# A change to a kernel

A Trainium2 kernel in raw Bass for eight cores. Each change is traced through the code before it is run; then its result is given, and at the end why.

## The inputs

From the reference program:

~~~python
kernel_name = 'mk_seq_preln_d1_jaxref_2048_8db6a9'
def setup_inputs(seed: int = 0):
    np.random.seed(seed)
    _w = jnp.asarray
    def _L0_attn_setup():
        import jax, jax.numpy as jnp
        import numpy as np
        HIDDEN = 2048
        NUM_HEADS = 16
        NUM_KV_HEADS = 16
        QK_NOPE = 128
        QK_ROPE = 64
        HEAD_DIM = QK_NOPE + QK_ROPE
        V_HEAD = 128
        KV_LORA = 512
        Q_LORA = 1536
        EPS = 1e-06
        def rmsnorm(x, w):
            var = jnp.mean(x * x, axis=-1, keepdims=True)
            return x * jax.lax.rsqrt(var + EPS) * w
        key = jax.random.key(seed)
        ks = jax.random.split(key, 8)
        s = lambda fan_in: 1.0 / np.sqrt(fan_in)
        return {'hidden_states': jax.random.normal(ks[0], (2, 2048, HIDDEN), jnp.float32), 'q_a_w': jax.random.normal(ks[1], (HIDDEN, Q_LORA), jnp.float32) * s(HIDDEN), 'q_a_ln_w': jnp.ones((Q_LORA,), jnp.float32), 'q_b_w': jax.random.normal(ks[2], (Q_LORA, NUM_HEADS * HEAD_DIM), jnp.float32) * s(Q_LORA), 'kv_a_w': jax.random.normal(ks[3], (HIDDEN, KV_LORA + NUM_KV_HEADS * QK_ROPE), jnp.float32) * s(HIDDEN), 'kv_a_ln_w': jnp.ones((KV_LORA,), jnp.float32), 'kv_b_w': jax.random.normal(ks[4], (KV_LORA, NUM_KV_HEADS * (QK_NOPE + V_HEAD)), jnp.float32) * s(KV_LORA), 'o_w': jax.random.normal(ks[5], (NUM_HEADS * V_HEAD, HIDDEN), jnp.float32) * s(NUM_HEADS * V_HEAD)}
    _L0_attn_in = _L0_attn_setup()
    def _L0_ffn_setup():
        import jax, jax.numpy as jnp
        import numpy as np
        TOPK = 2
        key = jax.random.key(seed)
        ks = jax.random.split(key, 6)
        B, T, H, S, r, ad = (2, 4096, 2048, 32, 16, 32)
        h = jax.random.normal(ks[0], (B, T, H), dtype=jnp.float32)
        Wr = jax.random.normal(ks[1], (S, H), dtype=jnp.float32) * 0.02
        U = jax.random.normal(ks[2], (S, H, r), dtype=jnp.float32) * 0.02
        V = jax.random.normal(ks[3], (S, r, H), dtype=jnp.float32) * 0.02
        attr = jax.random.normal(ks[4], (S, ad), dtype=jnp.float32) * 0.02
        Wa = jax.random.normal(ks[5], (1, ad), dtype=jnp.float32) * 0.02
        return {'h': h, 'Wr': Wr, 'U': U, 'V': V, 'attr': attr, 'Wa': Wa}
    _L0_ffn_in = _L0_ffn_setup()
    _d = {
        "L0_attn_hidden_states": _L0_attn_in["hidden_states"],
        "L0_attn_q_a_w": _L0_attn_in["q_a_w"],
        "L0_attn_q_a_ln_w": _L0_attn_in["q_a_ln_w"],
        "L0_attn_q_b_w": _L0_attn_in["q_b_w"],
        "L0_attn_kv_a_w": _L0_attn_in["kv_a_w"],
        "L0_attn_kv_a_ln_w": _L0_attn_in["kv_a_ln_w"],
        "L0_attn_kv_b_w": _L0_attn_in["kv_b_w"],
        "L0_attn_o_w": _L0_attn_in["o_w"],
        "L0_ffn_Wr": _L0_ffn_in["Wr"],
        "L0_ffn_U": _L0_ffn_in["U"],
        "L0_ffn_V": _L0_ffn_in["V"],
        "L0_ffn_attr": _L0_ffn_in["attr"],
        "L0_ffn_Wa": _L0_ffn_in["Wa"],
    }
    _x0 = _d["L0_attn_hidden_states"]
    _d["L0_attn_hidden_states"] = jax.random.normal(jax.random.fold_in(jax.random.key(seed), 1), (8, 2048, 2048), dtype=_x0.dtype)
    del _x0
    return _d
~~~

## The kernel

This version passes the check below. Parts that the changes do not touch are left out, as marked.

~~~python
import math
import contextlib
import numpy as np
import ml_dtypes
import concourse.bass as bass
import concourse.mybir as mybir
from concourse.bass_utils import run_bass_kernel_spmd
F32 = mybir.dt.float32
BF16 = mybir.dt.bfloat16
AX = mybir.AxisListType.X
ALU = mybir.AluOpType
ACT = mybir.ActivationFunctionType
T = 2048
D = 2048
NH = 16
DN = 128
DR = 64
DV = 128
QL = 1536
KL = 512
NE = 32
RK = 16
NTC = T // 128
SCALE = float(np.float32(1.0) / np.sqrt(np.float32(DN + DR)))
O_ID = 0
# ... lines 26 to 52 stand in the diff
P_VA = 50176
P_WR = 88576
P_AT = 25600
P_H2 = 66560
P_H2T = 68608
P_Z = 72704
P_ZT = 73728
# ... lines 60 to 70 stand in the diff
F_MX = 4560
F_T4 = 4562
# ... lines 73 to 76 left out
F_NB = 4575
F_RZ = 4577
NF = 4592
NX = 5
NA = 4
# ... lines 82 to 91 stand in the diff
        "at_st1", "at_st2", "o_pe", "x2_ev", "at_in0",
        "at_in1", "at_in2", "at_in3", "xr_in0", "xr_in1", "xr_in2", "xr_in3",
        "xr_in4", "out_st0", "out_st1", "out_st2", "out_st3", "out_st4",
# ... lines 95 to 102 stand in the diff
        return big.rearrange("p (f t) -> p f t", t=stride)[:, :, 0:w]
    pad = stride - w
    big = arena[:, base - pad: base - pad + n * stride]
    return big.rearrange("p (f t) -> p f t", t=stride)[:, :, pad:stride]
# ... lines 107 to 110 left out
def proj_groups(h):
    pair = (h + 1) // 2
    qr = [("qr", pair, t) for t in ((0, 1) if h % 2 else (2, 3))] if pair < NH // 2 else []
    if h == 0:
        qr = [("qr", 0, t) for t in range(4)]
    kn = [("kn", h, t) for t in range(4)]
    qn = [("qn", h, t) for t in range(4)]
    v = [("v", h, t) for t in range(4)]
    nk, nq = [("nk", h, 0)], [("nq", h, 0)]
    order = kn + qn[:1] + nk + qn[1:] + qr + v[:1] + nq + v[1:]
# ... lines 121 to 128 left out
def fill_table(h):
# ... lines 130 to 138 left out
    done = spent = 0
    at = 0
    for n in range(LAST_FILL + 1):
        spent += own[n]
        goal = total * (n + 1) / (LAST_FILL + 1)
        while todo and (spent + done < goal or n == LAST_FILL):
            num, kind, whose, part, size, ns = todo[0]
# ... lines 146 to 155 left out
NQ_STEP = [next(n for n in range(NS) for p in FILL[h][n] if p[1] == "nq" and p[5] == p[6])
           if h + 1 < NH else None for h in range(NH)]
def ow_at(k):
    return A_OW + 2048 * k if k < 12 else 33792 + 2048 * (k - 12)
# ... lines 160 to 167 stand in the diff
    ow = nc.dram_tensor("ow", [NH * DV, D], F32, kind="ExternalInput").ap()
    wrt = nc.dram_tensor("wrt", [128, 16 * NE], F32, kind="ExternalInput").ap()
    ua = nc.dram_tensor("ua", [128, 16 * NE * RK], F32, kind="ExternalInput").ap()
    va = nc.dram_tensor("va", [128, 4 * D], F32, kind="ExternalInput").ap()
# ... lines 172 to 176 left out
    kr_spill = nc.dram_tensor("kr_spill", [NH * DR, T], BF16, kind="Internal").ap()
    attn_spill = nc.dram_tensor("attn_spill", [T, NH * DV], BF16, kind="Internal").ap()
# ... lines 179 to 182 left out
    with contextlib.ExitStack() as es:
        AB = es.enter_context(nc.sbuf_tensor("AB", [128, NB], BF16))
        AF = es.enter_context(nc.sbuf_tensor("AF", [128, NF], F32))
        PS = es.enter_context(nc.psum_tensor("PS", [128, 4096], F32))
        S = {n: es.enter_context(nc.semaphore(n)) for n in SEMS}
        def B(off, w, p0=0, p1=128):
            return AB[p0:p1, off:off + w]
        def F(off, w, p0=0, p1=128):
            return AF[p0:p1, off:off + w]
        def PB(b, o=0, w=512, p0=0, p1=128):
# ... lines 193 to 198 stand in the diff
            return XRING[c % NX][:, 512 * g:512 * g + 512]
        def PBH(b, o=0, w=1024):
            return PS[:, 512 * b:512 * b + 512].bitcast(BF16)[:, o:o + w]
        def ST(i):
            return AF[:, F_ST + i: F_ST + i + 1]
# ... lines 204 to 207 left out
        def sync_program(e):
            e.dma_start(B(O_ID, 128), ident_h).then_inc(S["const"], 16)
            e.dma_start(B(O_KEEP, 128), keep_h).then_inc(S["const"], 16)
# ... lines 211 to 229 stand in the diff
                    sync_load_kr(e, h + 1)
                for qg in range(4):
                    n = 4 * h + qg
                    e.wait_ge(S["at_ev"], n + 1)
                    dst = attn_spill[512 * qg:512 * qg + 512, 128 * h:128 * (h + 1)].rearrange(
# ... lines 235 to 237 left out
            for b in range(NAT):
                e.wait_ge(S[f"at_st{b}"], 16 * len(range(b, 4 * NH, NAT)))
# ... lines 240 to 254 left out
                        sync_load_x(e, c + NX)
            for b in range(NX):
# ... lines 257 to 262 stand in the diff
            dst = B(P_AT + 2048 * (c % NA), 2048).rearrange("p (f t) -> p f t", t=128)
            e.dma_start_transpose(dst, attn_spill[128 * c:128 * (c + 1), :]).then_inc(
                S[f"at_in{c % NA}"], 16)
        def sync_load_x(e, c):
            e.dma_start(XRING[c % NX], x[128 * c:128 * (c + 1), :]).then_inc(
                S[f"xr_in{c % NX}"], 16)
# ... lines 269 to 283 stand in the diff
                    S["wow"], 16)
            for h in range(NH):
                if h + 2 < NH:
                    e.wait_ge(S["pj_pe"], G_BASE[h + 1])
                    pool_load_head(e, h + 2)
                if h == NH - 1:
                    e.wait_ge(S["pj_pe"], G_BASE[NH])
                    for k in range(12, 16):
                        e.dma_start(B(ow_at(k), 2048), ow[128 * k:128 * (k + 1), :]).then_inc(
                            S["wow"], 16)
                    e.dma_start(B(P_WR, 512), wrt).then_inc(S["wffn"], 16)
                    for k in range(2):
                        e.dma_start(B(P_UA + 4096 * k, 4096),
                                    ua[:, 4096 * k:4096 * (k + 1)]).then_inc(S["wffn"], 16)
                    for k in range(2):
                        e.dma_start(B(P_VA + 4096 * k, 4096),
                                    va[:, 4096 * k:4096 * (k + 1)]).then_inc(S["wffn"], 16)
                for n, (qg, j, r) in enumerate(STEPS):
                    if j >= 4 * qg:
                        st = NS * h + n
                        e.wait_ge(S["exp_act"], st + 1)
# ... lines 305 to 368 stand in the diff
            for h in range(NH):
                for n in range(NS):
                    st = NS * h + n
                    if st + 1 < NS * NH:
# ... lines 373 to 378 left out
            e.wait_ge(S["wow"], 256)
            e.wait_ge(S["at_ev"], 4 * NH)
            for i in range(NTC + 3):
                pe_out_step(e, i)
        def pe_out_step(e, i):
            if i < NTC:
                e.wait_ge(S[f"at_in{i % NA}"], 16 * (i // NA + 1))
            if i == 1:
                e.wait_ge(S["wffn"], 16 * 5)
# ... lines 388 to 440 left out
        def pe_proj(e, num, kind, whose, part, first, end, size):
            bank = 6 + num % 2
            b = whose % 2
            if first == 0:
                if num >= 2:
                    e.wait_ge(S["pj_ev"], num - 1)
                if kind in ("kn", "v"):
                    e.wait_ge(S[f"wkv{b}"], 16 * (whose // 2 + 1))
                elif kind == "qn":
                    e.wait_ge(S[f"wq{b}"], 16 * (whose // 2 + 1))
                elif kind == "qr":
                    e.wait_ge(S[f"wr{b}"], 16 * (whose // 2 + 1))
                else:
# ... lines 454 to 470 stand in the diff
                else:
                    rope, t = divmod(k, 4)
                    ones = O_ONE + 32 * (1 + b) if rope and kind == "nq" else O_ONE
                    m = e.matmul(PB(bank, 0, 512, 32 * t, 32 * t + 32), B(ones, 32),
# ... lines 475 to 478 left out
        def pe_scores(e, st):
# ... lines 480 to 482 left out
            if n == 0:
                e.wait_ge(S["pj_ev"], place(h, "nq") + 1)
# ... lines 485 to 490 left out
            e.matmul(PB(st % 2, o, w), B(A_KR + 2048 * b + 128 * j, 128),
                     B(A_QR + 2048 * ((h // 2) % 2) + q0, w), start=False, stop=True,
                     skip_group_check=True).then_inc(S["s_pe"], 1)
        def pe_pv(e, st):
# ... lines 495 to 498 left out
            if n == 0:
                e.wait_ge(S["pj_ev"], G_BASE[h + 1])
# ... lines 501 to 504 left out
            order = [*range(r + 1, 4), r] if masked else range(4)
            opened = set()
            for i in order:
                if masked and i == r:
                    e.wait_ge(S["mask_rdy"], 16 * h + j + 1)
                m = e.matmul(PB(2 + 2 * (gen % 2) + i // 2, 129 * (i % 2), 129),
                             B(p + 128 * i, 128), B(A_V + 2112 * (h % 2) + 132 * j, 129),
                             start=(j == 0 and i // 2 not in opened), stop=False,
# ... lines 513 to 592 stand in the diff
                    for num, kind, whose, part, _, end, size in FILL[h][n]:
                        if end == size:
                            dve_proj(e, num, kind, whose, part)
# ... lines 596 to 598 left out
                        dve_gen(e, st - 1)
# ... lines 600 to 605 stand in the diff
                    if g == 0:
                        e.wait_ge(S[f"xr_in{i % NX}"], 16 * (i // NX + 1))
                    e.wait_ge(S["o_pe"], 4 * i + g + 1)
                    e.tensor_add(XR(i, g), PB((4 * i + g) % 3), XR(i, g)).then_inc(S["x2_ev"], 1)
                if i >= 3:
                    c = i - 3
                    e.wait_ge(S["out_pe"], 4 * c + g + 1)
                    e.scalar_tensor_tensor(XR(c, g), PB(3), ST(S_F0 + c % 3), XR(c, g),
                                           ALU.mult, ALU.add).then_inc(S["out_ev"], 1)
                if i < NTC:
                    e.drain()
                    e.bn_stats(F(F_BN + 6 * g, 6), XR(i, g))
            if i < NTC:
                e.drain()
                e.bn_aggr(F(F_ST + S_MEAN, 2), F(F_BN, 24))
                e.drain()
                e.tensor_scalar(ST(S_VARR), ST(S_VAR), 1e-5, None, ALU.add).then_inc(
# ... lines 623 to 628 left out
            if 1 <= i <= NTC:
# ... lines 630 to 646 left out
                e.scalar_tensor_tensor(ga, em, 1.0, F(F_AWB, 32), ALU.mult, ALU.mult,
                                       accum_out=ST(S_GA))
                if c >= 2:
                    e.wait_ge(S["zt_pe"], c - 1)
                e.drain()
# ... lines 652 to 654 left out
                e.tensor_tensor(z, hu, em.unsqueeze(2).to_broadcast([128, NE, RK]),
                                ALU.mult).then_inc(S["z_rdy"], 1)
        def dve_proj(e, num, kind, whose, part):
            bank = 6 + num % 2
            b = whose % 2
            e.wait_ge(S["pj_pe"], num + 1)
            if kind in ("nk", "nq"):
                e.tensor_reduce(F(F_MX + (kind == "nk"), 1), PB(bank), AX, ALU.max).then_inc(
# ... lines 663 to 666 left out
            if kind == "v":
# ... lines 668 to 674 stand in the diff
                    if h >= 1:
                        e.wait_ge(S["pj_pe"], place(h - 1, "nq") + 1)
                    dve_squares(e, A_KN + 2048 * (h % 2), A_KR + 2048 * (h % 2))
# ... lines 678 to 680 left out
        def dve_squares(e, nope, rope):
            e.drain()
            e.tensor_tensor(B(A_SQ, 2048), B(nope, 2048), B(nope, 2048), ALU.mult)
            e.tensor_tensor(B(A_SQ + 2048, 2048), B(rope, 2048), B(rope, 2048),
                            ALU.mult).then_inc(S["sq_rdy"], 1)
        def dve_bound(e):
            e.drain()
            for q in range(4):
                e.tensor_copy(F(F_T4 + 2 * q, 2, 0, 32), F(F_MX, 2, 32 * q, 32 * q + 32))
            e.drain()
            e.tensor_reduce(F(F_M2, 2, 0, 32),
                            F(F_T4, 8, 0, 32).rearrange("p (g c) -> p c g", c=2), AX, ALU.max)
            e.drain()
            e.tensor_tensor(F(F_PR, 1, 0, 32), F(F_M2, 1, 0, 32), F(F_M2 + 1, 1, 0, 32),
                            ALU.mult).then_inc(S["bp_rdy"], 1)
# ... lines 696 to 701 left out
        def dve_gen(e, st):
# ... lines 703 to 712 left out
            e.drain()
            e.tensor_tensor(
                B(A_AT + 512 * (gen % NAT), 512).rearrange("p (b i v) -> p b i v", b=2, v=128),
# ... lines 716 to 746 stand in the diff
                for n, (qg, j, r) in enumerate(STEPS):
# ... lines 748 to 752 left out
                    e.activation(B(A_P + 512 * (st % NP) + o, w), PB(st % 2, o, w), ACT.Exp,
                                 bias=F(F_NB + h % 2, 1), scale=SCALE).then_inc(S["exp_act"], 1)
# ... lines 755 to 758 left out
        def act_bound(e, h):
            e.wait_ge(S["bp_rdy"], h + 1)
            e.activation(F(F_LR, 1, 0, 32), F(F_PR, 1, 0, 32), ACT.Ln, bias=0.0,
                         scale=1.0).then_inc(S["bl_act"], 1)
            e.wait_ge(S["bl_act"], h + 1)
            e.activation(F(F_RT2, 1, 0, 32), F(F_LR, 1, 0, 32), ACT.Exp, bias=0.0,
                         scale=0.5).then_inc(S["bs_act"], 1)
        def act_out_step(e, i):
# ... lines 767 to 788 left out
            if 1 <= i <= NTC:
                e.wait_ge(S["m8_rdy"], i)
                e.activation(F(F_ESB, 32), PB(7, 0, NE), ACT.Exp, bias=ST(S_NEGM1), scale=1.0,
                             accum_out=ST(S_ZR)).then_inc(S["re_act"], 1)
# ... lines 793 to 809 left out
def rows_in(w):
    k = w.shape[0] // 128
# ... lines 812 to 819 stand in the diff
        2, 1, 0, 3)).reshape(NH // 2, 128, QL)
    kvb = np.asarray(inputs["L0_attn_kv_b_w"], dtype=f32).reshape(4, 128, NH, 2, 128)
    kvb = np.ascontiguousarray(kvb.transpose(2, 1, 3, 0, 4)).reshape(NH, 128, 1024)
    ow = np.ascontiguousarray(inputs["L0_attn_o_w"], dtype=f32)
    wrt = rows_in(np.asarray(inputs["L0_ffn_Wr"], dtype=f32).T)
    ua = rows_in(np.asarray(inputs["L0_ffn_U"], dtype=f32).transpose(1, 0, 2).reshape(D, NE * RK))
    va = rows_in(np.asarray(inputs["L0_ffn_V"], dtype=f32).reshape(NE * RK, D))
    attrt = np.ascontiguousarray(np.asarray(inputs["L0_ffn_attr"], dtype=f32).T)
# ... lines 828 to 834 stand in the diff
    x = np.ascontiguousarray(np.asarray(inputs["L0_attn_hidden_states"], dtype=np.float32))
# ... lines 836 to 843 left out
~~~

## The check

Each version is built for the chip and then run in the instruction-level simulator with its race detector on. The run must end, and the outputs must be finite and agree with the reference within bounds. A version can fail by a data race, a semaphore race, a deadlock, NaN or inf, wrong values, a read of memory that it has not written, or a refusal by the build. The simulator fills memory that was never written with NaN and refuses most reads of bytes that still belong to an earlier tile. The race detector takes semaphore waits and drains, with what follows from them, as order. Queue order serves between TensorE's matmuls and transposes, except in the row-tile case below; on another engine it does not order a compute instruction's write after an earlier compute instruction's read, whatever the distance. It also counts as data races, when nothing orders them, two engines on one PSUM bank and 32-partition quadrant, reads included; two matmuls from different row tiles of one tiling mode into one bank and quadrant; and two Pool instructions in which different Q7 cores both read or both write the same 16 partitions, the cores being counted from each operand's start partition. A wait on an engine's compute instruction covers its earlier compute instructions. Most reads of SBUF or PSUM bytes last written under another tensor's name are refused, padding included.

## Change 1, to the kernel above

~~~diff
--- before.py
+++ after.py
@@ -26,27 +26,30 @@
 O_ATTRB = 656
 O_WAB = 128
 O_ONE = 576
+O_ONEF = 256
 O_KEEP = 864
 O_LN1 = 1024
 O_QLAT = 33792
-O_WBIG = 58368
-O_LN1T = 82944
-O_QLT = 84992
-O_TRB = 86528
 O_KVLAT = 88576
 NB = 96768
 A_OW = 1024
-A_WQ = 25600
-A_WR = 28672
-A_WKV = 31744
+A_W0 = 66560
+A_W1 = 25600
+A_SQ = 29696
 A_QN = 58368
 A_QR = 62464
-A_KN = 66560
-A_V = 70656
-A_KR = 74880
-A_SQ = 78976
+A_KN = 70656
+A_V = 74752
+A_KR = 78976
 A_P = 83072
 A_AT = 86144
+L_W = 58368
+L_X = 64512
+L_H = 72704
+L_KR = 72704
+L_SQ = 76800
+L_QACC = 80896
+L_KVACC = 84992
 NP = 6
 NAT = 3
 P_UA = 41984
@@ -60,11 +63,13 @@
 F_QLN = 128
 F_KVLN = 140
 F_ST = 144
+F_EPS = F_ST + 47
 F_ESB = F_ST + 48
 F_MASKF = F_ST + 80
 F_SC2 = F_ST + 112
 F_XB = 304
 F_X2S = 2352
+F_RQ = 2352
 F_BN = 4400
 F_RT = 4432
 F_AWB = 4528
@@ -82,10 +87,11 @@
 (S_SSUM, S_M, S_S2, S_VARR, S_RSTD, S_MX, S_NEGMS, S_Z, S_LNZ, S_B2,
  S_MEAN, S_VAR, S_NEGM1, S_ZR, S_S2G, S_DEN, S_REC, S_GA, S_F0, S_F1, S_F2,
  S_SB, S_SC, S_T0, S_T1) = range(25)
-SEMS = ("const", "small", "wqa", "wkva", "wow", "wffn",
-        "aw_act", "x_in", "ln_var", "ln_log", "ln_rstd", "ln_out",
-        "rms_var", "rms_log", "rms_rstd", "rms_out", "tr_pe", "tr_ev",
-        "qraw_pe", "qraw_ev", "kv_pe", "kv_ev", "kr_st", "consts",
+SEMS = ("const", "small", "wow", "wffn",
+        "aw_act", "x_in0", "x_in1", "x_in2", "x_in3", "ln_var", "ln_log", "ln_rstd", "ln_out",
+        "one_rdy", "ax_pe", "ax_ev", "u_pe", "u_ev", "usq", "uacc", "slog", "srstd",
+        "wa0", "wa1", "wa2", "wa3", "wa4", "wa5", "wb0", "wb1", "wb2",
+        "kr_st0", "kr_st1", "kr_st2", "kr_st3",
         "wq0", "wq1", "wr0", "wr1", "wkv0", "wkv1", "kr_in0", "kr_in1",
         "set_rdy", "pj_pe", "pj_ev", "sq_rdy", "bp_rdy", "bl_act", "bs_act",
         "bias_rdy", "s_pe", "exp_act", "mask_rdy", "pv_pe", "at_ev", "at_st0",
@@ -95,8 +101,43 @@
         "l2_var", "l2_log", "l2_rstd", "h2_rdy", "t2_pe", "t2_ev", "hu_pe",
         "m8_rdy", "re_act", "z_rdy", "zt_pe", "zt_ev", "out_pe", "out_ev",
         "awb_pe")
-TR_B = 7 * NTC
-TR_E = TR_B + 3 * NTC
+NE1 = 6
+NKV = 4
+NQ0 = 4
+NKR = 16
+NBLK = 24
+NU = 6
+NSQ = 4
+def unit_order():
+    first = [(0, n) for n in range(4)] + [(1, n) for n in range(4)]
+    first += [(0, 4), (0, 5), (1, 4), (1, 5)]
+    first += [(g, n) for g in (2, 3) for n in range(NE1)]
+    return first + [(g, n) for n in range(NE1, NBLK) for g in range(4)]
+UNITS = unit_order()
+UNIT = {u: i for i, u in enumerate(UNITS)}
+def aux_order():
+    def t(*cs):
+        return [("t", c, half) for c in cs for half in range(2)]
+    order = t(0, 1, 2, 3, 4) + [("kv", 0, 0)] + t(5, 6, 7) + [("kv", 1, 0)]
+    order += t(8, 9, 10, 11) + [("kv", 2, 0)] + t(12, 13, 14, 15) + [("kv", 3, 0)]
+    return order + [("q", g, 0) for g in range(4)]
+AUX = {a: i for i, a in enumerate(aux_order())}
+SUMS = {a: i for i, a in enumerate(a for a in aux_order() if a[0] != "t")}
+SQUARED = [u for u in UNITS if u[1] < NKR]
+SQ_AT = {u: i for i, u in enumerate(SQUARED)}
+ADDED = {u: i for i, u in enumerate(u for u in SQUARED if u[1] not in (0, NQ0))}
+def weight_at(n):
+    return O_QLAT + 2048 * (6 + n) if n < NE1 else L_W + 2048 * ((n - NE1) % 3)
+def weight_sem(n):
+    return f"wa{n}" if n < NE1 else f"wb{(n - NE1) % 3}"
+def weight_count(n):
+    return 16 if n < NE1 else 16 * ((n - NE1) // 3 + 1)
+def a_wkv(b):
+    return A_W1 if b else A_W0
+def a_wq(b):
+    return a_wkv(b) + 1024
+def a_wr(b):
+    return a_wkv(b) + 2560
 def strided_cols(arena, base, n, stride, w, limit=NB):
     if base + n * stride <= limit:
         big = arena[:, base: base + n * stride]
@@ -160,8 +201,7 @@
 def build():
     nc = bass.Bass("TRN2", target_bir_lowering=False)
     x = nc.dram_tensor("x", [T, D], F32, kind="ExternalInput").ap()
-    qa = nc.dram_tensor("qa", [D, QL], F32, kind="ExternalInput").ap()
-    kva = nc.dram_tensor("kva", [D, QL], F32, kind="ExternalInput").ap()
+    wab = nc.dram_tensor("wab", [NBLK, 128, 2048], F32, kind="ExternalInput").ap()
     qbn = nc.dram_tensor("qbn", [NH, 128, QL], F32, kind="ExternalInput").ap()
     qbr = nc.dram_tensor("qbr", [NH // 2, 128, QL], F32, kind="ExternalInput").ap()
     kvb = nc.dram_tensor("kvb", [NH, 128, 1024], F32, kind="ExternalInput").ap()
@@ -193,6 +233,7 @@
             return PS[p0:p1, 512 * b + o: 512 * b + o + w]
         def BF(off, w):
             return AB[:, off:off + 2 * w].bitcast(F32)
+        XIN = (F(F_XB, 2048), F(F_X2S, 2048), BF(L_X, 2048), BF(L_X + 4096, 2048))
         XRING = (F(F_XB, 2048), F(F_X2S, 2048), BF(89088, 2048), BF(A_QN, 2048),
                  BF(A_QR, 2048))
         def XR(c, g):
@@ -211,19 +252,19 @@
             e.dma_start(F(F_QLN, 12), qln).then_inc(S["const"], 16)
             e.dma_start(F(F_KVLN, 4), kvln).then_inc(S["const"], 16)
             for c in range(NTC):
-                if c >= 1:
-                    e.wait_ge(S["ln_out"], c)
-                e.dma_start(F(F_XB, 2048), x[128 * c:128 * (c + 1), :]).then_inc(S["x_in"], 16)
-            for c in range(NTC):
-                e.wait_ge(S["tr_ev"], TR_B + 3 * c + 2)
-                src = B(O_LN1T, 1024).rearrange("p (f t) -> p f t", t=128)
-                dst = kr_spill[0:1024, 128 * c:128 * (c + 1)].rearrange(
-                    "(f p) t -> p f t", p=128)
-                e.dma_start(dst, src).then_inc(S["kr_st"], 16)
-            e.wait_ge(S["kr_st"], 16 * NTC)
-            e.wait_ge(S["set_rdy"], 1)
-            sync_load_kr(e, 0)
-            sync_load_kr(e, 1)
+                if c >= 4:
+                    e.wait_ge(S["ln_out"], c - 3)
+                e.dma_start(XIN[c % 4], x[128 * c:128 * (c + 1), :]).then_inc(
+                    S[f"x_in{c % 4}"], 16)
+            for p in range(NH // 2):
+                for g in range(4):
+                    e.wait_ge(S["u_ev"], UNIT[g, NKR + p] + 1)
+                    e.dma_start(kr_spill[128 * p:128 * (p + 1), 512 * g:512 * (g + 1)],
+                                B(L_KR + 512 * g, 512)).then_inc(S[f"kr_st{g}"], 16)
+                if p == 1:
+                    e.wait_ge(S["set_rdy"], 1)
+                    sync_load_kr(e, 0)
+                    sync_load_kr(e, 1)
             for h in range(NH):
                 if 1 <= h < NH - 1:
                     e.wait_ge(S["s_pe"], NS * h)
@@ -257,6 +298,9 @@
                 e.wait_ge(S[f"out_st{b}"], 16 * len(range(b, NTC, NX)))
         def sync_load_kr(e, h):
             b = h % 2
+            if b == 0:
+                for g in range(4):
+                    e.wait_ge(S[f"kr_st{g}"], 16 * (h // 2 + 1))
             e.dma_start(B(A_KR + 2048 * b, 2048, 64 * b, 64 * b + 64),
                         kr_spill[64 * h:64 * h + 64, :]).then_inc(S[f"kr_in{b}"], 16)
         def sync_load_at(e, c):
@@ -269,15 +313,29 @@
         def gpsimd_program(e):
             e.dma_start(B(O_ATTRB, NE, 0, NE), attrt).then_inc(S["small"], 16)
             e.dma_start(B(O_WAB, 128, 0, NE), wac).then_inc(S["small"], 16)
-            for k in range(16):
-                e.dma_start(B(O_WBIG + 1536 * k, 1536),
-                            qa[128 * k:128 * (k + 1), :]).then_inc(S["wqa"], 16)
-            e.wait_ge(S["qraw_pe"], NTC)
-            for k in range(16):
-                e.dma_start(B(O_WBIG + 1536 * k, 1536),
-                            kva[128 * k:128 * (k + 1), :]).then_inc(S["wkva"], 16)
-            e.wait_ge(S["kv_pe"], NTC)
+            for n in range(4):
+                pool_load_block(e, n)
+            for n in range(4, NE1):
+                if n == 4:
+                    e.wait_ge(S["x_in3"], 16)
+                pool_load_block(e, n)
+            e.memset(BF(O_ONEF, 128), 1.0).then_inc(S["one_rdy"], 1)
+            for n in range(1, 4):
+                pool_add(e, 0, n)
+            e.wait_ge(S["x_in3"], 32)
+            for n in range(NE1, NE1 + 3):
+                pool_load_block(e, n)
+            for g, n in UNITS[4:4 * NE1]:
+                if n not in (0, NQ0):
+                    pool_add(e, g, n)
+            for n in range(NE1, NKR):
+                for g in range(4):
+                    pool_add(e, g, n)
+                pool_load_block(e, n + 3)
+            for n in range(NKR, NBLK - 3):
+                pool_load_block(e, n + 3)
             pool_load_head(e, 0)
+            e.wait_ge(S["u_pe"], len(UNITS))
             pool_load_head(e, 1)
             for k in range(12):
                 e.dma_start(B(ow_at(k), 2048), ow[128 * k:128 * (k + 1), :]).then_inc(
@@ -305,64 +363,93 @@
                         dg = B(A_P + 512 * (st % NP) + 128 * r, 128)
                         e.tensor_tensor(dg, dg, B(O_KEEP, 128), ALU.mult).then_inc(
                             S["mask_rdy"], 1)
+        def pool_load_block(e, n):
+            if n >= NE1 + 3:
+                e.wait_ge(S["u_pe"], UNIT[3, n - 3] + 1)
+            e.dma_start(B(weight_at(n), 2048), wab[n]).then_inc(S[weight_sem(n)], 16)
+        def pool_add(e, g, n):
+            u = g, n
+            e.wait_ge(S["usq"], SQ_AT[u] + 1)
+            if ADDED[u] >= 1:
+                e.wait_ge(S["uacc"], ADDED[u])
+            acc = BF(L_KVACC + 1024 * (g % 2) if n < NQ0 else L_QACC + 1024 * g, 512)
+            e.tensor_tensor(acc, acc, BF(L_SQ + 1024 * (ADDED[u] % NSQ), 512), ALU.add).then_inc(
+                S["uacc"], 1)
         def pool_load_head(e, h):
             b = h % 2
-            e.dma_start(B(A_WKV + 1024 * b, 1024), kvb[h]).then_inc(S[f"wkv{b}"], 16)
-            e.dma_start(B(A_WQ + 1536 * b, 1536), qbn[h]).then_inc(S[f"wq{b}"], 16)
+            e.dma_start(B(a_wkv(b), 1024), kvb[h]).then_inc(S[f"wkv{b}"], 16)
+            e.dma_start(B(a_wq(b), 1536), qbn[h]).then_inc(S[f"wq{b}"], 16)
             for p in ((0,) if h == 0 else ((h + 1) // 2,) if h % 2 and h + 1 < NH else ()):
-                e.dma_start(B(A_WR + 1536 * (p % 2), 1536), qbr[p]).then_inc(
+                e.dma_start(B(a_wr(p % 2), 1536), qbr[p]).then_inc(
                     S[f"wr{p % 2}"], 16)
-        def pe_transposes(e, src_off, cnt, bank):
-            for i in range(cnt):
-                m = e.matmul(PB(bank, 128 * i, 128), B(src_off + 128 * i, 128), B(O_ID, 128),
-                             start=True, stop=True, skip_group_check=True)
-            m.then_inc(S["tr_pe"], 1)
-        def pe_lora(e, c, done):
+        def pe_ln_transposes(e, c):
+            e.wait_ge(S["ln_out"], c + 1)
+            for half in range(2):
+                a = AUX["t", c, half]
+                if a >= 2:
+                    e.wait_ge(S["ax_ev"], a - 1)
+                for k in range(8):
+                    m = e.transpose(PBH(a % 2, 128 * k, 128),
+                                    B(L_H + 2048 * (c % 2) + 1024 * half + 128 * k, 128),
+                                    B(O_ID, 128))
+                m.then_inc(S["ax_pe"], 1)
+        def pe_unit(e, g, n):
+            u = UNIT[g, n]
+            if n == 0:
+                e.wait_ge(S["ax_ev"], AUX["t", 4 * g + 3, 1] + 1)
+            if g == 0:
+                e.wait_ge(S[weight_sem(n)], weight_count(n))
+            if u >= NU:
+                e.wait_ge(S["u_ev"], u - NU + 1)
             for k in range(16):
-                for b in range(3):
-                    m = e.matmul(PB(b), B(O_LN1 + 2048 * k + 128 * c, 128),
-                                 B(O_WBIG + 1536 * k + 512 * b, 512),
-                                 start=(k == 0), stop=(k == 15), skip_group_check=True)
-            m.then_inc(done, 1)
+                m = e.matmul(PB(2 + u % NU), B(weight_at(n) + 128 * k, 128),
+                             B(O_LN1 + 2048 * k + 512 * g, 512),
+                             start=(k == 0), stop=(k == 15), skip_group_check=True)
+            m.then_inc(S["u_pe"], 1)
+        def pe_sum(e, kind, g):
+            a = AUX[kind, g, 0]
+            e.wait_ge(S["ax_ev"], a - 1)
+            e.wait_ge(S["uacc"], ADDED[g, NQ0 - 1 if kind == "kv" else NKR - 1] + 1)
+            acc = L_KVACC + 1024 * (g % 2) if kind == "kv" else L_QACC + 1024 * g
+            e.matmul(PB(a % 2), BF(O_ONEF, 128), BF(acc, 512), start=True, stop=True,
+                     skip_group_check=True).then_inc(S["ax_pe"], 1)
         def tensor_program(e):
             e.wait_ge(S["small"], 32)
             e.matmul(PB(7, 0, NE), B(O_WAB, 128, 0, NE), B(O_ATTRB, NE, 0, NE),
                      start=True, stop=True).then_inc(S["awb_pe"], 1)
             e.wait_ge(S["const"], 64)
             e.wait_ge(S["aw_act"], 1)
-            for c in range(NTC):
-                n = 7 * c
-                e.wait_ge(S["ln_out"], c + 1)
+            for c in range(4):
+                pe_ln_transposes(e, c)
+            for n in range(4):
+                pe_unit(e, 0, n)
+            pe_ln_transposes(e, 4)
+            e.wait_ge(S["one_rdy"], 1)
+            pe_sum(e, "kv", 0)
+            for c in range(5, 8):
+                pe_ln_transposes(e, c)
+            for n in range(4):
+                pe_unit(e, 1, n)
+            pe_unit(e, 0, 4)
+            pe_sum(e, "kv", 1)
+            pe_unit(e, 0, 5)
+            pe_unit(e, 1, 4)
+            pe_unit(e, 1, 5)
+            for g in (2, 3):
+                for c in range(4 * g, 4 * g + 4):
+                    pe_ln_transposes(e, c)
+                for n in range(5):
+                    pe_unit(e, g, n)
+                pe_sum(e, "kv", g)
+                pe_unit(e, g, 5)
+            for n in range(NE1, NBLK):
                 for g in range(4):
-                    if c >= 1 or g >= 2:
-                        e.wait_ge(S["tr_ev"], n if g == 0 else n + g - 1)
-                    pe_transposes(e, O_LN1T + 512 * g, 4, 3 if g % 2 == 0 else 7)
-                if c == 0:
-                    e.wait_ge(S["wqa"], 256)
-                e.wait_ge(S["tr_ev"], n + 4)
-                if c >= 1:
-                    e.wait_ge(S["qraw_ev"], c)
-                pe_lora(e, c, S["qraw_pe"])
-                e.wait_ge(S["rms_out"], c + 1)
-                for g in range(3):
-                    e.wait_ge(S["tr_ev"], n + 4 + g - 1)
-                    pe_transposes(e, O_QLT + 512 * g, 4, 3 if g % 2 == 0 else 7)
-            e.wait_ge(S["wkva"], 256)
-            e.wait_ge(S["qraw_ev"], NTC)
-            pe_lora(e, 0, S["kv_pe"])
-            for c in range(NTC):
-                n = TR_B + 3 * c
-                e.wait_ge(S["kv_ev"], c + 1)
-                if c + 1 < NTC:
-                    pe_lora(e, c + 1, S["kv_pe"])
-                e.wait_ge(S["tr_ev"], n)
-                pe_transposes(e, O_TRB, 4, 3)
-                pe_transposes(e, O_TRB + 512, 4, 7)
-                e.wait_ge(S["rms_out"], NTC + c + 1)
-                e.wait_ge(S["tr_ev"], n + 1)
-                pe_transposes(e, O_QLT, 4, 3)
+                    pe_unit(e, g, n)
+                if n == NKR:
+                    for g in range(4):
+                        pe_sum(e, "q", g)
             e.wait_ge(S["set_rdy"], 1)
-            e.wait_ge(S["tr_ev"], TR_E)
+            e.wait_ge(S["u_ev"], len(UNITS))
             for num, (kind, whose, part, size, _) in enumerate(GROUPS[0]):
                 pe_proj(e, num, kind, whose, part, 0, size, size)
             pe_scores(e, 0)
@@ -454,17 +541,17 @@
                     e.wait_ge(S["sq_rdy"], 2 * whose + (1 if kind == "nk" else 2))
             for k in range(first, end):
                 if kind == "kn":
-                    m = e.matmul(PB(bank), B(A_WKV + 1024 * b + 128 * k, 128),
+                    m = e.matmul(PB(bank), B(a_wkv(b) + 128 * k, 128),
                                  B(O_KVLAT + 2048 * k + 512 * part, 512),
                                  start=(k == 0), stop=(k == size - 1), skip_group_check=True)
                 elif kind == "v":
                     t, kk = divmod(k, 4)
                     m = e.matmul(PB(bank, 128 * t, 128),
                                  B(O_KVLAT + 2048 * kk + 128 * (4 * part + t), 128),
-                                 B(A_WKV + 1024 * b + 512 + 128 * kk, 128),
+                                 B(a_wkv(b) + 512 + 128 * kk, 128),
                                  start=(k == 0), stop=(k == size - 1), skip_group_check=True)
                 elif kind in ("qn", "qr"):
-                    w = (A_WQ if kind == "qn" else A_WR) + 1536 * b
+                    w = a_wq(b) if kind == "qn" else a_wr(b)
                     m = e.matmul(PB(bank), B(w + 128 * k, 128),
                                  B(O_QLAT + 2048 * k + 512 * part, 512),
                                  start=(k == 0), stop=(k == size - 1), skip_group_check=True)
@@ -513,80 +600,81 @@
                              skip_group_check=True)
                 opened.add(i // 2)
             m.then_inc(S["pv_pe"], 1)
-        def dve_ln(e, idx, src, dst):
-            e.reduce_sum(ST(S_SSUM), src, axis=AX)
+        def dve_ln_pair(e, c):
+            for i in (c, c + 1):
+                e.wait_ge(S[f"x_in{i % 4}"], 16 * (i // 4 + 1))
+                for g in range(4):
+                    e.bn_stats(F(F_BN + 6 * g, 6), XIN[i % 4][:, 512 * g:512 * g + 512])
+                e.drain()
+                e.bn_aggr(F(F_T4 + 2 * (i % 2), 2), F(F_BN, 24))
+                e.drain()
+                e.tensor_scalar(ST(S_F0 + i % 2), F(F_T4 + 2 * (i % 2) + 1, 1), 1e-5, None,
+                                ALU.add).then_inc(S["ln_var"], 1)
+            for i in (c, c + 1):
+                e.wait_ge(S["ln_rstd"], i + 1)
+                if i >= 2:
+                    e.wait_ge(S["ax_pe"], AUX["t", i - 2, 1] + 1)
+                e.tensor_scalar(B(L_H + 2048 * (i % 2), 2048), XIN[i % 4],
+                                F(F_T4 + 2 * (i % 2), 1), ST(S_T0 + i % 2),
+                                ALU.subtract, ALU.mult).then_inc(S["ln_out"], 1)
+        def dve_kv_out(e, g):
+            e.wait_ge(S["srstd"], SUMS["kv", g, 0] + 1)
+            for n in range(4):
+                e.scalar_tensor_tensor(B(O_KVLAT + 2048 * n + 512 * g, 512),
+                                       PB(2 + UNIT[g, n] % NU), F(F_KVLN + n, 1),
+                                       BF(L_KVACC + 1024 * (g % 2), 512),
+                                       ALU.mult, ALU.mult).then_inc(S["u_ev"], 1)
+        def dve_q_out(e, g, n):
+            u = UNIT[g, n]
+            e.wait_ge(S["u_pe"], u + 1)
+            e.wait_ge(S["usq"], SQ_AT[g, n] + 1)
+            e.tensor_scalar_mul(B(O_QLAT + 2048 * (n - NQ0) + 512 * g, 512), PB(2 + u % NU),
+                                F(F_QLN + n - NQ0, 1)).then_inc(S["u_ev"], 1)
+        def dve_kr_out(e, g, n):
+            u = UNIT[g, n]
+            e.wait_ge(S["u_pe"], u + 1)
+            if n > NKR:
+                e.wait_ge(S[f"kr_st{g}"], 16 * (n - NKR))
+            e.tensor_copy(B(L_KR + 512 * g, 512), PB(2 + u % NU)).then_inc(S["u_ev"], 1)
+        def vector_program(e):
+            e.memset(F(F_EPS, 1), 1e-6)
             e.drain()
-            e.tensor_scalar_mul(ST(S_M), ST(S_SSUM), 1.0 / D)
-            e.drain()
-            e.scalar_tensor_tensor(B(O_TRB, 2048), src, ST(S_M), src, ALU.subtract, ALU.mult,
-                                   accum_out=ST(S_S2))
-            e.drain()
-            e.tensor_scalar(ST(S_VARR), ST(S_S2), 1.0 / D, 1e-5, ALU.mult, ALU.add).then_inc(
-                S["ln_var"], 1)
-            e.wait_ge(S["ln_rstd"], idx + 1)
-            e.tensor_scalar(dst, src, ST(S_M), ST(S_RSTD), ALU.subtract, ALU.mult).then_inc(
-                S["ln_out"], 1)
-        def dve_rms(e, idx, src, n, dst):
-            e.drain()
-            e.scalar_tensor_tensor(B(O_TRB, n), src, 1.0, src, ALU.mult, ALU.mult,
-                                   accum_out=ST(S_SB))
-            e.drain()
-            e.tensor_scalar(ST(S_SC), ST(S_SB), 1.0 / n, 1e-6, ALU.mult, ALU.add).then_inc(
-                S["rms_var"], 1)
-            e.wait_ge(S["rms_rstd"], idx + 1)
-            e.tensor_scalar_mul(dst, src, ST(S_LNZ)).then_inc(S["rms_out"], 1)
-        def dve_tr_out(e, n, dst, bank, cnt):
-            e.wait_ge(S["tr_pe"], n + 1)
-            e.tensor_copy(dst, PB(bank, 0, 128 * cnt)).then_inc(S["tr_ev"], 1)
-        def dve_tr_scaled(e, n, dst, bank, w):
-            e.wait_ge(S["tr_pe"], n + 1)
-            for i in range(4):
-                m = e.tensor_scalar_mul(B(dst + 2048 * i, 128), PB(bank, 128 * i, 128),
-                                        F(w + i, 1))
-            m.then_inc(S["tr_ev"], 1)
-        def vector_program(e):
             e.wait_ge(S["const"], 64)
-            e.wait_ge(S["x_in"], 16)
-            dve_ln(e, 0, F(F_XB, 2048), B(O_LN1T, 2048))
-            for c in range(NTC):
+            dve_ln_pair(e, 0)
+            dve_ln_pair(e, 2)
+            dve_ln_pair(e, 4)
+            dve_kv_out(e, 0)
+            dve_ln_pair(e, 6)
+            dve_ln_pair(e, 8)
+            dve_kv_out(e, 1)
+            dve_q_out(e, 0, 4)
+            dve_q_out(e, 0, 5)
+            dve_ln_pair(e, 10)
+            dve_q_out(e, 1, 4)
+            dve_q_out(e, 1, 5)
+            dve_ln_pair(e, 12)
+            dve_kv_out(e, 2)
+            dve_q_out(e, 2, 4)
+            dve_ln_pair(e, 14)
+            dve_q_out(e, 2, 5)
+            dve_kv_out(e, 3)
+            dve_q_out(e, 3, 4)
+            dve_q_out(e, 3, 5)
+            for n in range(NE1, NKR):
                 for g in range(4):
-                    dve_tr_out(e, 7 * c + g,
-                               strided_cols(AB, O_LN1 + 8192 * g + 128 * c, 4, 2048, 128),
-                               3 if g % 2 == 0 else 7, 4)
-                if c + 1 < NTC:
-                    e.wait_ge(S["x_in"], 16 * (c + 2))
-                    dve_ln(e, c + 1, F(F_XB, 2048), B(O_LN1T, 2048))
-                e.wait_ge(S["qraw_pe"], c + 1)
-                e.tensor_copy(F(F_X2S, QL), PS[:, 0:QL]).then_inc(S["qraw_ev"], 1)
-                dve_rms(e, c, F(F_X2S, QL), QL, B(O_QLT, QL))
-                for g in range(3):
-                    dve_tr_scaled(e, 7 * c + 4 + g, O_QLAT + 8192 * g + 128 * c,
-                                  3 if g % 2 == 0 else 7, F_QLN + 4 * g)
-            for c in range(NTC):
-                n = TR_B + 3 * c
-                e.wait_ge(S["kv_pe"], c + 1)
-                e.tensor_copy(B(O_TRB, 512), PB(1))
-                e.tensor_copy(B(O_TRB + 512, 512), PB(2))
-                e.tensor_copy(F(F_X2S, KL), PB(0)).then_inc(S["kv_ev"], 1)
-                if c >= 1:
-                    e.wait_ge(S["kr_st"], 16 * c)
-                dve_tr_out(e, n, B(O_LN1T, 512), 3, 4)
-                dve_tr_out(e, n + 1, B(O_LN1T + 512, 512), 7, 4)
-                dve_rms(e, NTC + c, F(F_X2S, KL), KL, B(O_QLT, 512))
-                dve_tr_scaled(e, n + 2, O_KVLAT + 128 * c, 3, F_KVLN)
-            e.memset(B(O_ONE, 32), 1.0)
-            e.memset(B(O_ONE + 32, 64), 0.0)
-            e.drain()
-            e.memset(B(O_ONE + 32, 32, 0, 64), 1.0)
-            e.memset(B(O_ONE + 64, 32, 64, 128), 1.0)
-            e.memset(B(A_KR, 2048, 64, 128), 0.0)
-            e.memset(B(A_KR + 2048, 2048, 0, 64), 0.0)
-            e.memset(strided_cols(AB, A_V + 128, 16, 132, 1), 1.0)
-            e.memset(strided_cols(AB, A_V + 2112 + 128, 16, 132, 1), 1.0).then_inc(
-                S["set_rdy"], 1)
+                    dve_q_out(e, g, n)
+            for g in range(4):
+                dve_kr_out(e, g, NKR)
+            e.wait_ge(S["srstd"], 8)
+            dve_settings(e)
+            for n in range(NKR + 1, NBLK):
+                for g in range(4):
+                    dve_kr_out(e, g, n)
             for num, (kind, whose, part, _, _) in enumerate(GROUPS[0]):
                 dve_proj(e, num, kind, whose, part)
             dve_bias(e, 0)
+            for g in range(4):
+                e.wait_ge(S[f"kr_st{g}"], 16 * (NH // 2))
             for h in range(NH):
                 for n in range(NS):
                     st = NS * h + n
@@ -600,6 +688,17 @@
             dve_gen(e, NS * NH - 1)
             for i in range(NTC + 3):
                 dve_out_step(e, i)
+        def dve_settings(e):
+            e.memset(B(O_ONE, 32), 1.0)
+            e.memset(B(O_ONE + 32, 64), 0.0)
+            e.drain()
+            e.memset(B(O_ONE + 32, 32, 0, 64), 1.0)
+            e.memset(B(O_ONE + 64, 32, 64, 128), 1.0)
+            e.memset(B(A_KR, 2048, 64, 128), 0.0)
+            e.memset(B(A_KR + 2048, 2048, 0, 64), 0.0)
+            e.memset(strided_cols(AB, A_V + 128, 16, 132, 1), 1.0)
+            e.memset(strided_cols(AB, A_V + 2112 + 128, 16, 132, 1), 1.0).then_inc(
+                S["set_rdy"], 1)
         def dve_out_step(e, i):
             for g in range(4):
                 if i < NTC:
@@ -668,7 +767,11 @@
                 dst = strided_cols(AB, A_V + 2112 * b + 528 * part, 4, 132, 128)
             else:
                 dst = B({"kn": A_KN, "qn": A_QN, "qr": A_QR}[kind] + 2048 * b + 512 * part, 512)
-            e.tensor_copy(dst, PB(bank)).then_inc(S["pj_ev"], 1)
+            if kind in ("qn", "qr"):
+                m = e.tensor_tensor(dst, PB(bank), F(F_RQ + 512 * part, 512), ALU.mult)
+            else:
+                m = e.tensor_copy(dst, PB(bank))
+            m.then_inc(S["pj_ev"], 1)
             for h in range(NH):
                 if num == place(h, "kn"):
                     e.wait_ge(S[f"kr_in{h % 2}"], 16 * (h // 2 + 1))
@@ -716,31 +819,101 @@
                 PV(gen)[:, :, :, 0:128],
                 F(F_RZ + 4 * (gen % 2), 4).rearrange("p (b i s) -> p b i s", b=2, s=1).to_broadcast(
                     [128, 2, 2, 128]), ALU.mult).then_inc(S["at_ev"], 1)
-        def act_ln(e, idx):
-            e.wait_ge(S["ln_var"], idx + 1)
-            e.activation(ST(S_T0), ST(S_VARR), ACT.Ln, bias=0.0, scale=1.0).then_inc(
-                S["ln_log"], 1)
-            e.wait_ge(S["ln_log"], idx + 1)
-            e.activation(ST(S_RSTD), ST(S_T0), ACT.Exp, bias=0.0, scale=-0.5).then_inc(
-                S["ln_rstd"], 1)
-        def act_rms(e, idx):
-            e.wait_ge(S["rms_var"], idx + 1)
-            e.activation(ST(S_T1), ST(S_SC), ACT.Ln, bias=0.0, scale=1.0).then_inc(
-                S["rms_log"], 1)
-            e.wait_ge(S["rms_log"], idx + 1)
-            e.activation(ST(S_LNZ), ST(S_T1), ACT.Exp, bias=0.0, scale=-0.5).then_inc(
-                S["rms_rstd"], 1)
+        def act_ln(e, c):
+            e.wait_ge(S["ln_var"], c + 1)
+            e.activation(ST(S_T0 + c % 2), ST(S_F0 + c % 2), ACT.Ln, bias=0.0,
+                         scale=1.0).then_inc(S["ln_log"], 1)
+            e.wait_ge(S["ln_log"], c + 1)
+            e.activation(ST(S_T0 + c % 2), ST(S_T0 + c % 2), ACT.Exp, bias=0.0,
+                         scale=-0.5).then_inc(S["ln_rstd"], 1)
+        def act_ln_out(e, c):
+            for half in range(2):
+                a = AUX["t", c, half]
+                e.wait_ge(S["ax_pe"], a + 1)
+                e.activation(strided_cols(AB, O_LN1 + 16384 * half + 128 * c, 8, 2048, 128),
+                             PBH(a % 2).rearrange("p (f t) -> p f t", t=128),
+                             ACT.Copy).then_inc(S["ax_ev"], 1)
+        def act_square(e, g, n):
+            u = UNIT[g, n]
+            e.wait_ge(S["u_pe"], u + 1)
+            if n == 0:
+                if g >= 2:
+                    e.wait_ge(S["u_ev"], UNIT[g - 2, 3] + 1)
+                dst = BF(L_KVACC + 1024 * (g % 2), 512)
+            elif n == NQ0:
+                dst = BF(L_QACC + 1024 * g, 512)
+            else:
+                i = ADDED[g, n]
+                if i >= NSQ:
+                    e.wait_ge(S["uacc"], i - NSQ + 1)
+                dst = BF(L_SQ + 1024 * (i % NSQ), 512)
+            e.activation(dst, PB(2 + u % NU), ACT.Square).then_inc(S["usq"], 1)
+        def act_scale(e, kind, g):
+            a, i = AUX[kind, g, 0], SUMS[kind, g, 0]
+            e.wait_ge(S["ax_pe"], a + 1)
+            dst = BF(L_KVACC + 1024 * (g % 2), 512) if kind == "kv" else F(F_RQ + 512 * g, 512)
+            e.activation(dst, PB(a % 2), ACT.Ln, bias=F(F_EPS, 1),
+                         scale=1.0 / (KL if kind == "kv" else QL)).then_inc(S["ax_ev"], 1)
+            e.wait_ge(S["ax_ev"], a + 1)
+            e.activation(dst, dst, ACT.Exp, bias=0.0, scale=-0.5).then_inc(
+                S["srstd"], 1)
         def scalar_program(e):
             e.wait_ge(S["awb_pe"], 1)
             e.activation(F(F_AWB, NE), PB(7, 0, NE), ACT.Sigmoid, bias=0.0,
                          scale=1.0).then_inc(S["aw_act"], 1)
-            act_ln(e, 0)
-            for c in range(NTC):
-                if c + 1 < NTC:
-                    act_ln(e, c + 1)
-                act_rms(e, c)
-            for c in range(NTC):
-                act_rms(e, NTC + c)
+            for c in range(2):
+                act_ln(e, c)
+            for c in range(2):
+                act_ln_out(e, c)
+            for c in range(2, 4):
+                act_ln(e, c)
+            for c in range(2, 4):
+                act_ln_out(e, c)
+            for n in range(4):
+                act_square(e, 0, n)
+            for c in range(4, 6):
+                act_ln(e, c)
+            act_ln_out(e, 4)
+            act_scale(e, "kv", 0)
+            act_ln_out(e, 5)
+            for c in range(6, 8):
+                act_ln(e, c)
+            for c in range(6, 8):
+                act_ln_out(e, c)
+            for c in range(8, 10):
+                act_ln(e, c)
+            for n in range(4):
+                act_square(e, 1, n)
+            act_square(e, 0, 4)
+            act_scale(e, "kv", 1)
+            act_square(e, 0, 5)
+            for c in range(10, 12):
+                act_ln(e, c)
+            act_square(e, 1, 4)
+            act_square(e, 1, 5)
+            for c in range(8, 10):
+                act_ln_out(e, c)
+            for c in range(10, 12):
+                act_ln_out(e, c)
+            for c in range(12, 14):
+                act_ln(e, c)
+            for n in range(5):
+                act_square(e, 2, n)
+            act_scale(e, "kv", 2)
+            for c in range(14, 16):
+                act_ln(e, c)
+            act_square(e, 2, 5)
+            for c in range(12, 16):
+                act_ln_out(e, c)
+            for n in range(5):
+                act_square(e, 3, n)
+            act_scale(e, "kv", 3)
+            act_square(e, 3, 5)
+            for n in range(NE1, NKR):
+                for g in range(4):
+                    act_square(e, g, n)
+            for g in range(4):
+                act_scale(e, "q", g)
             act_bound(e, 0)
             for h in range(NH):
                 e.wait_ge(S["bias_rdy"], h + 1)
@@ -812,8 +985,11 @@
     return np.ascontiguousarray(w.reshape(k, 128, -1).transpose(1, 0, 2)).reshape(128, -1)
 def prep_inputs(inputs):
     f32 = np.float32
-    qa = np.ascontiguousarray(inputs["L0_attn_q_a_w"], dtype=f32)
-    kva = np.ascontiguousarray(inputs["L0_attn_kv_a_w"], dtype=f32)
+    qa = np.asarray(inputs["L0_attn_q_a_w"], dtype=f32)
+    kva = np.asarray(inputs["L0_attn_kv_a_w"], dtype=f32)
+    wab = np.concatenate([kva[:, :KL], qa, kva[:, KL:]], axis=1)
+    wab = np.ascontiguousarray(wab.reshape(16, 128, NBLK, 128).transpose(2, 1, 0, 3)).reshape(
+        NBLK, 128, 2048)
     qb = np.asarray(inputs["L0_attn_q_b_w"], dtype=f32).reshape(12, 128, NH, DN + DR)
     qbn = np.ascontiguousarray(qb[..., :DN].transpose(2, 1, 0, 3)).reshape(NH, 128, QL)
     qbr = np.ascontiguousarray(qb[..., DN:].reshape(12, 128, NH // 2, 2 * DR).transpose(
@@ -828,7 +1004,7 @@
     wac = np.ascontiguousarray(np.asarray(inputs["L0_ffn_Wa"], dtype=f32)[0][:, None].repeat(128, 1))
     qln = np.ascontiguousarray(np.asarray(inputs["L0_attn_q_a_ln_w"], dtype=f32).reshape(12, 128).T)
     kvln = np.ascontiguousarray(np.asarray(inputs["L0_attn_kv_a_ln_w"], dtype=f32).reshape(4, 128).T)
-    return dict(qa=qa, kva=kva, qbn=qbn, qbr=qbr, kvb=kvb, ow=ow, wrt=wrt,
+    return dict(wab=wab, qbn=qbn, qbr=qbr, kvb=kvb, ow=ow, wrt=wrt,
                 ua=ua, va=va, attrt=attrt, wac=wac, qln=qln, kvln=kvln)
 def kernel(**inputs):
     shared = prep_inputs(inputs)
~~~

### Trace

1. Hunks in order.
- Constants: new SBUF map (`A_W0`, `A_W1`, `L_*`), `O_ONEF`, `F_EPS`, `F_RQ`; per-slot semaphores replace the old phase-1 ones.
- Tables `UNITS`, `AUX`, `SUMS`, `SQ_AT`, `ADDED`; weight slots `weight_at`.
- `XIN`: four input buffers. `sync_program`: x loads in four slots, kr stores per `g`, `sync_load_kr` waits.
- Pool: block loads, `pool_add`, head loads at new places.
- PE: transposes to banks 0-1, units to banks 2-7, sums by a ones matmul.
- DVE: layer norm in pairs, kv/q/kr evacuation; `dve_settings`; `dve_proj` multiplies by `F_RQ`.
- ACT: squares, scales, transposed copies.
- Host: `wab`.

2. Space. O_LN1 spans 1024..33792, O_QLAT 33792..58368 (12×2048), L_W 58368..64512 (3×2048), XIN 2 and 3 at 64512..72704, L_H 72704..76800, L_SQ 76800..80896 (4×1024), L_QACC 80896..84992, L_KVACC 84992..87040, O_KVLAT 88576..96768. `A_P` and `A_AT` lie on L_QACC/L_KVACC. Early blocks 0..5 sit at O_QLAT+2048*(6..11), 46080..58368, which are q columns for n-NQ0=6..11, that is n=10..15. Their first write is `dve_q_out(e,0,10)`, after u_pe for unit (0,10), issued after every unit of n<6. PE completes in order, so those reads are finished. Closed.

3. O_ONEF=256: `BF(256,128)` covers 256..512. O_WAB is 128..256, O_ONE 576..672, O_ATTRB 656..688. `dve_settings` writes O_ONE 576..672 over O_ATTRB, read only by the first matmul; the vector chain reaches it through u_pe. The ones operand is fp32 against an fp32 accumulator, M=128, N=512, one bank: legal.

4. F map. F_T4=4562 holds 8 columns to 4570; layer norm uses 4. F_EPS=191 lies after S_T1 (144+24=168) and before F_ESB=192. `act_scale` reads F_EPS after `ax_pe`, which follows layer norm, which follows DVE's memset and drain; ln_var gives the order. F_RQ=2352..4400 equals F_X2S, XIN[1]. Its last read is `ln_out` of c=13; `act_scale` q comes much later. XRING[1] overwrites F_X2S through `sync_load_x`, whose first calls are among omitted lines; the last qn/qr DVE read lies in head 15's projection, before at_ev completes. The sync program waits at_st before loads in the printed end of the head loop. Closed subject to the omitted order.

5. x ring. Chunk c≥4 waits `ln_out`≥c-3, so c-4 is normalised. XIN[2], XIN[3] are 64512..72704. L_KR and L_H share 72704. Pool: blocks 0..3, then `x_in3`≥16 merely paces; later `x_in3`≥32 likewise. Does another increment meet it? x_in3 32 needs chunk 7 after chunk 3 consumed: `ln_out`≥4 separates them. x_in0: chunk 4 waits ln_out 1, after DVE's wait for 16. Closed.
DVE wait on `x_in3` 16 in pair 2, Pool's wait 16 can be passed while chunk 7's increment arrives; a ge wait satisfied by either 16 alone or more. Is Pool's wait at 16 ordered with chunk 7's increments? Chunk 3's full 16 is already in before chunk 7 starts, so the wait is met by chunk 3's alone.

6. Layer norm pair. `bn_stats` for i=c+1 writes F_BN after `bn_aggr` of c read it; a drain stands after bn_aggr. Next pair's bn_stats: last bn_aggr drained. F_T4 slot i%2 is rewritten by bn_aggr of pair c+2 after the earlier tensor_scalar read it; between them stands a drain after bn_stats. ST(S_F0+i%2) is rewritten after ACT's Ln read it: DVE waited `ln_rstd`. ACT's Exp writes S_T0; DVE reads it; ACT's next Ln rewrites S_T0 after ln_var of the next pair, whose DVE increment covers earlier instructions. The first `tensor_scalar` to S_F0 precedes a wait. L_H slot i%2 waits AUX t(i-2) half 1. S_T0+1=S_T1: distinct.

7. AUX order versus PE order. t0..t4, kv0, t5..7, kv1, t8..11, kv2, t12..15, kv3, q. PE issues: transposes 0-3, units, t4, kv0, t5-7, units (1,0..3), (0,4), kv1, then others, g=2: t8-11, five units, kv2, (2,5), g=3 alike. Same. `UNITS` order: (0,0..3),(1,0..3),(0,4),(0,5),(1,4),(1,5),(2,0..5),(3,0..5), then n from 6. PE order agrees.
Counts: 32 t + 4 kv + 4 q = 40. `ax_ev` increments on ACT in order: t0..3; t4; kv0 (ACT: act_ln_out 4, scale kv0, out 5); 6,7; kv1; t8..11; kv2; t12..15; kv3; q. Matches. `act_scale` waits its own `ax_ev` a+1: right.
PE transposes: a≥2 waits ax_ev≥a-1, freeing bank a%2. pe_sum waits a-1 too.

8. Bank reuse by units: u≥6 waits `u_ev`≥u-5, freeing u-6. u_ev increments on DVE in order: kv0 (u0-3), kv1 (4-7), q(0,4) u8, (0,5) u9, (1,4) u10, (1,5) u11, kv2 12-15, (2,4) 16, (2,5) 17, kv3, 22, 23: matches UNITS. n≥6, g inner: matches.
Bank reads by ACT and DVE: kv_out waits `srstd`, after ACT squares; q_out waits `usq`≥SQ_AT+1. So ACT precedes DVE per bank. ACT square order matches SQUARED: (0,0..3), (1,0..3), (0,4),(0,5),(1,4),(1,5),(2,0..4),(2,5),(3,...). Good. Different banks otherwise: u mod 6 gives banks 2..7. Bank 7 held the first awb matmul: PE waits `aw_act`. Bank PBH transposes are bf16, 1024 columns, 2 KiB: exactly one bank.

9. Deadlock walk. Units (1,0),(1,1): u=4,5 use free banks. u=6 needs u_ev 1: `dve_kv_out(0)`, which needs srstd 1, kv0 sum, needing uacc for (0,3): Pool adds 1..3 of g 0 after usq. DVE before it: ln pairs 0,2,4. Pair 4 needs t(2),(3) ax_pe, and ln_rstd 5,6: ACT does act_ln 4,5 after squares 0..3, which need PE's first units. ax_pe t3 precedes. Good. Pool's adds of g 0 sit before the `x_in3`≥32 wait, which needs ln_out 4. Fine.
Pair 6 follows kv_out 0; needs act_ln 6,7, after out 5; fine. Pair 8: ln_out 8 needs ax_pe t6,7; act_ln 8,9 follow act_ln_out 6,7. PE: t5..7 then units (1,*) where u=6 needs u_ev 1 (met). ACT squares (1,n), then (0,4), u=8 needs u_ev 3, met by kv0's four. kv1 sum needs uacc (1,3): Pool order g,n in UNITS[4:24] skipping n 0 and 4: (1,1..3), (0,5), ... fine. L_SQ ring i≥4 waits uacc. PE (0,5) u=9 needs u_ev 4. (1,4) u=10 needs 5: dve_kv_out(1), after pairs 6, 8. ACT square (0,5) then act_ln 10,11: ln_var from DVE pair 10, after q_out (0,4),(0,5) whose usq exist. Good. (1,4): DVE pair 10's second part needs ax_pe t8,t9: no, i-2=8,9, transposes after (1,5). PE (1,5) u=11 needs u_ev 6: kv1. Fine; ACT squares (1,4),(1,5) need only u_pe and, for (1,5), `uacc` 4, already met at the kv1 sum. Transposes' ax_ev: ACT out 8,9 after squares. PE t10 needs ln_out 11. Good. Then units (2,0) u=12 needs u_ev 7; u=15 needs 10, (0,5); u=16 needs 11, q(1,4). DVE pair 12 needs ln 12,13 on ACT before squares (2,*) and t10,11: good. kv2 after squares. ACT act_ln 14,15 need ln_var from DVE pair 14 after kv_out 2, q(2,4): fine. (2,5) u=17 needs 12. PE then t12.. needs ln_out 13; t14 needs pair 14, needing t12,13. ACT square (2,5) before outs: fine. Units (3,*) u=18 needs 13..16, met. u=22,23 need u_ev 17,18, (2,4),(2,5) done.ACT's (2,0) write to L_KVACC waits `UNIT[g - 2, 3] + 1` = 4, after kv_out 0. No cycle remains.

10. Pool sums. `pool_add` order equals ADDED; each waits `usq` and its predecessor's `uacc`. The last trips: (g,15) gate `pe_sum("q")` after the n=16 units; weight 16 is loaded after the adds of n=13. Blocks n≥9 wait `UNIT[3, n - 3] + 1`, so the slot is free, and PE has already waited its previous `wb` count.

11. L_KR. `dve_kr_out(g,17)` waits kr_st 16; sync's store p=0 needs only u_ev. At p=1 sync waits `set_rdy`, set before the n=17 copies. Each kr_st wait is met before the next store can start, since that store needs the copy that waited. No mixing.

12. Does `dve_settings` destroy live data? A_KR (78976..83072) lies on L_SQ/L_QACC, A_V on L_H/L_SQ. `srstd`≥8 follows all q sums, hence all adds and transposes. A_KN buffer 1 is L_KR exactly; DVE waits kr_st 128 before the head loop, and head 0 uses buffer 0 (70656..72704). A_W0 lies in XIN; Pool reaches it after u_pe of (3,20). A_W1, A_OW lie in LN1: after `len(UNITS)`. A_SQ writes follow pj_pe.

13. Values. `wab` is [n][p][k][m], matching `weight_at(n) + 128 * k`. Columns are kv 4, q 12, kr 8 blocks: 24. The ones matmul broadcasts each token's sum to all partitions, and 1/512 or 1/1536 with 1e-6 inside Ln reproduces the norm. q normalisation is deferred to `F_RQ + 512 * part`, per token, for qn and qr alike.

14. Forecast: no fault was found. The riskiest access is kn of head 1 over L_KR, closed by `e.wait_ge(S[f"kr_st{g}"], 16 * (NH // 2))`. Residual doubt rests on the omitted out-phase waits and the size of the rewrite. A pass is expected.

Verdict before the run: it passes the check (chance of passing: 77 in 100).

### Result

The version passed the check. It also gave the right result on a Trainium2 chip.

## Why change 1 passed

A near version failed with a data race:

~~~text
RaceCondition: Single-core race (core 0)
WRITE(AB) without proper synchronization with prior op READ(AB) that updates kr_st0 to 128, but this WRITE only waited on kr_st0 >= 112. The prior op is SDMA packets on HWDGE queue of SP (qSPDynamicHW) engines 0,1,2,3,4,5,6,7,8,9,10,11,12,13,14,15 (#50 on engine 0).
Prior Instruction I-142 :  SP DMACopy out=[dt.bfloat16@kr_spill_set+1835008:[[2048, 128], [1, 512]]] in=[dt.bfloat16@AB_set+72704:[[96768, 128], [1, 512]]] queue=qSPDynamicHW mode=Copy oob_is_err=True cce_op=AluOpType.bypass single_packet=False ant_dge_precooked=True  update:S[kr_st0]+=16
[cut]
~~~

From that version to this one:

~~~diff
--- before.py
+++ after.py
@@ -674,4 +674,6 @@
                 dve_proj(e, num, kind, whose, part)
             dve_bias(e, 0)
+            for g in range(4):
+                e.wait_ge(S[f"kr_st{g}"], 16 * (NH // 2))
             for h in range(NH):
                 for n in range(NS):
~~~

The easiest place to break was `L_KR`, the staging buffer of the kr stores. `L_KR = 72704` with 2048 columns is exactly the second `A_KN` slot (`A_KN = 70656`, plus 2048). The last stores, p=7, read `B(L_KR + 512 * g, 512)`. Inside the kr phase each copy with `n > NKR` waits `16 * (n - NKR)`, at most 112 for n=23, which covers the store before it and not the one it feeds. Head 1's kn groups, run by DVE as head 0's fill, write that slot through `dve_proj`. The added loop `e.wait_ge(S[f"kr_st{g}"], 16 * (NH // 2))` makes DVE wait 128 on all four semaphores before the head loop.

The near version lacks only this loop. Its message names a DMA from `AB_set+72704` to `kr_spill_set+1835008`, row 896 = 128*7, so p=7, g=0; the store brings `kr_st0` to 128 while the writer "only waited on kr_st0 >= 112". The writing instruction is cut; likely it is head 1's first kn copy. `sync_load_kr` for head 14 does wait 128, but far too late. The rule, from the message and the Trainium skill ("DMA: Bandwidth & Descriptors"): a DMA's read is over for certain at its full semaphore count, and a smaller count of that semaphore does not show it.

The trace in hindsight. The forecast was right. Steps 12 and 14 decided it, naming the `L_KR` overlap and its wait. Step 5 says Pool's wait is "met by chunk 3's alone" and calls the 16-wait pacing; `x_in3` at 16 is indeed unambiguous, because chunk 7 waits `ln_out` 4, after DVE saw 16. Step 9's "u=15 needs 10, (0,5)" and "u=16 needs 11, q(1,4)" hold: both agree with `u - NU + 1`, and `u_ev` 10 is u=9, (0,5). Its "no" about pair 10 is false: for i=10 and 11 the wait on `AUX["t", i - 2, 1] + 1` does need t8 and t9, which PE issues after (1,5). There is still no cycle, since of DVE (1,5) needs only `u_ev` 6, from `dve_kv_out(e, 1)`, which runs before pair 10. Step 3's claim that O_ATTRB is overwritten holds: 656..672 overlap. Steps 4 and 14 rest on left-out output-phase lines, which the pass settles for the simulator and the stated chip run for the result.

To carry over. When a DMA's staging buffer is reused by a later phase, check that the later writer waits for the last store's full count, since waits inside the loop cover only the store before.
